# Layer-0 attention-value accumulation on the tensor engine spread over two schedule steps, with the copy and output steps of those blocks, and everything timed from them, moved to match

A Trainium2 kernel in raw Bass, reviewed for correctness before it was run.

## The reference

~~~python
import numpy as np
import jax
import jax.numpy as jnp
def _softmax(x, axis=-1):
    return jax.nn.softmax(x, axis=axis)
def _gelu(x):
    return jax.nn.gelu(x, approximate=True)
def _silu(x):
    return jax.nn.silu(x)
def _sigmoid(x):
    return jax.nn.sigmoid(x)
def _layernorm(x, axis=-1, eps=1e-05):
    m = jnp.mean(x, axis=axis, keepdims=True)
    v = jnp.var(x, axis=axis, keepdims=True)
    return (x - m) / jnp.sqrt(v + eps)
def _scatter_add(tgt, idx, src, axis=0):
    return tgt.at[idx].add(src)
def _segment_sum(src, seg, n):
    return jax.ops.segment_sum(src, seg, n)
kernel_name = 'mk_flamingo_gated_d2_seqx_r8_46d15c'
def setup_inputs(seed: int=0):
    np.random.seed(seed)
    _w = jnp.asarray
    def _rec_inputs():
        import jax
        import jax.numpy as jnp
        _rk = jax.random.key(seed)
        x = 7.22e-05 + 1 * jax.random.normal(jax.random.fold_in(_rk, 1), (2, 256, 128), jnp.float32)
        _lenS = 256 - jax.random.randint(jax.random.fold_in(_rk, 7), (2,), 0, max(1, 256 // 4) + 1, jnp.int32)
        _lenS2 = 512 - jax.random.randint(jax.random.fold_in(_rk, 8), (2,), 0, max(1, 512 // 4) + 1, jnp.int32)
        _ctx_1024P = jax.random.normal(jax.random.fold_in(_rk, 11), (2, 16, 128), jnp.float32)
        _ctx_1024c = jax.random.dirichlet(jax.random.fold_in(_rk, 511), 0.3 * jnp.ones((16,), jnp.float32), (2, 512))
        _ctx_1024t = jnp.einsum('bsk,bkd->bsd', _ctx_1024c, _ctx_1024P)
        _ctx_1024t = _ctx_1024t * jax.lax.rsqrt(jnp.mean(jnp.square(_ctx_1024t)) + 1e-12) * 0.953939
        ctx_1024 = 4.13588e-05 + 0.999923 * (_ctx_1024t + 0.3 * jax.random.normal(jax.random.fold_in(_rk, 611), (2, 512, 128), jnp.float32))
        _validS = jnp.arange(256)[None, :] < _lenS[:, None]
        _validS2 = jnp.arange(512)[None, :] < _lenS2[:, None]
        _causal = jnp.tril(jnp.ones((256, 256), dtype=bool))
        mask_1x1xSxS2_bk0 = jnp.logical_not(jnp.broadcast_to(_validS2[0:1, None, None, :], (1, 1, 256, 512)))
        mask_BxSxS2_bk1 = jnp.broadcast_to(_validS2[:, None, :], (2, 256, 512))
        _g = jax.random.normal(jax.random.fold_in(_rk, 9001), (2, 2), jnp.float32)
        _g = jnp.sign(_g) * jnp.maximum(jnp.abs(_g), 1.0) + (_g == 0) * 1.0
        g_xattn = _g[0]
        g_ffn = _g[1]
        return (x, ctx_1024, mask_1x1xSxS2_bk0, mask_BxSxS2_bk1, g_xattn, g_ffn)
    x, ctx_1024, mask_1x1xSxS2_bk0, mask_BxSxS2_bk1, g_xattn, g_ffn = _rec_inputs()
    def _L0_xattn_setup():
        import jax, jax.numpy as jnp
        import numpy as np
        import math
        EMBED_DIM = 128
        NUM_HEADS = 16
        HEAD_DIM = EMBED_DIM // NUM_HEADS
        B, S = (4, 256)
        key = jax.random.key(seed)
        ks = jax.random.split(key, 7)
        std = math.sqrt(2.0 / EMBED_DIM)
        inp = {'query': jax.random.normal(ks[0], (B, S, EMBED_DIM), dtype=jnp.float32), 'key': jax.random.normal(ks[1], (B, S, EMBED_DIM), dtype=jnp.float32), 'value': jax.random.normal(ks[2], (B, S, EMBED_DIM), dtype=jnp.float32), 'Wq': jax.random.normal(ks[3], (EMBED_DIM, EMBED_DIM), dtype=jnp.float32) * std, 'bq': jnp.zeros((EMBED_DIM,), dtype=jnp.float32), 'Wk': jax.random.normal(ks[4], (EMBED_DIM, EMBED_DIM), dtype=jnp.float32) * std, 'bk': jnp.zeros((EMBED_DIM,), dtype=jnp.float32), 'Wv': jax.random.normal(ks[5], (EMBED_DIM, EMBED_DIM), dtype=jnp.float32) * std, 'bv': jnp.zeros((EMBED_DIM,), dtype=jnp.float32), 'Wo': jax.random.normal(ks[6], (EMBED_DIM, EMBED_DIM), dtype=jnp.float32) * std, 'bo': jnp.zeros((EMBED_DIM,), dtype=jnp.float32), 'mask': jnp.tril(jnp.ones((S, S), dtype=bool))[None, None, :, :]}
        return inp
    _L0_xattn_all = _L0_xattn_setup()
    _L0_xattn_in = {k: v for k, v in _L0_xattn_all.items() if k in ('Wq', 'bq', 'Wk', 'bk', 'Wv', 'bv', 'Wo', 'bo')}
    del _L0_xattn_all
    def _L0_ffn_setup():
        import jax, jax.numpy as jnp
        import numpy as np
        IN_FEATURES = 128
        ACT_BITS = 4
        def _hadamard(size: int) -> np.ndarray:
            h = np.array([[1.0]], dtype=np.float64)
            while h.shape[0] < size:
                h = np.block([[h, h], [h, -h]])
            return (h / np.sqrt(size)).astype(np.float32)
        def _quantize_activations(x, bits=ACT_BITS):
            pos = 2 ** (bits - 1) - 1
            neg = 2 ** (bits - 1)
            scale = jnp.clip(jnp.max(jnp.abs(jax.lax.stop_gradient(x)), axis=-1, keepdims=True), 1e-05) / pos
            q = jnp.clip(jnp.round(x / scale), -neg, pos) * scale
            return x + jax.lax.stop_gradient(q - x)
        def _ternary_quantize_ste(w):
            scale = jnp.clip(jnp.mean(jnp.abs(jax.lax.stop_gradient(w)), axis=1, keepdims=True), 1e-05)
            n = w / scale
            tern = jnp.where(n > 0.5, 1.0, jnp.where(n < -0.5, -1.0, 0.0))
            q = tern * scale
            return w + jax.lax.stop_gradient(q - w)
        key = jax.random.key(seed)
        k1, k2 = jax.random.split(key)
        x = jax.random.normal(k1, (8, 1024, IN_FEATURES), dtype=jnp.float32)
        bound = 1.0 / np.sqrt(IN_FEATURES)
        weight = jax.random.uniform(k2, (128, IN_FEATURES), dtype=jnp.float32, minval=-bound, maxval=bound)
        return {'x': x, 'weight': weight}
    _L0_ffn_all = _L0_ffn_setup()
    _L0_ffn_in = {k: v for k, v in _L0_ffn_all.items() if k in ('weight',)}
    del _L0_ffn_all
    def _L1_xattn_setup():
        import jax, jax.numpy as jnp
        import numpy as np
        D_MODEL = 128
        NUM_HEADS = 16
        D_K = 64
        D_V = 64
        B, L = (2, 256)
        key = jax.random.key(seed)
        ks = jax.random.split(key, 12)
        std_qk = np.sqrt(2.0 / (D_MODEL + D_K)).astype(np.float32)
        std_v = np.sqrt(2.0 / (D_MODEL + D_V)).astype(np.float32)
        return {'input_Q': jax.random.normal(ks[0], (B, L, D_MODEL), jnp.float32), 'input_K': jax.random.normal(ks[1], (B, L, D_MODEL), jnp.float32), 'input_V': jax.random.normal(ks[2], (B, L, D_MODEL), jnp.float32), 'attn_mask': jax.random.randint(ks[3], (B, L, L), 0, 2).astype(jnp.bool_), 'W_Q': std_qk * jax.random.normal(ks[4], (NUM_HEADS * D_K, D_MODEL), jnp.float32), 'b_Q': jnp.zeros((NUM_HEADS * D_K,), jnp.float32), 'W_K': std_qk * jax.random.normal(ks[5], (NUM_HEADS * D_K, D_MODEL), jnp.float32), 'b_K': jnp.zeros((NUM_HEADS * D_K,), jnp.float32), 'W_V': std_v * jax.random.normal(ks[6], (NUM_HEADS * D_V, D_MODEL), jnp.float32), 'b_V': jnp.zeros((NUM_HEADS * D_V,), jnp.float32), 'W_out': std_v * jax.random.normal(ks[7], (D_MODEL, NUM_HEADS * D_V), jnp.float32), 'b_out': jnp.zeros((D_MODEL,), jnp.float32)}
    _L1_xattn_all = _L1_xattn_setup()
    _L1_xattn_in = {k: v for k, v in _L1_xattn_all.items() if k in ('W_Q', 'b_Q', 'W_K', 'b_K', 'W_V', 'b_V', 'W_out', 'b_out')}
    del _L1_xattn_all
    def _L1_ffn_setup():
        import jax, jax.numpy as jnp
        import numpy as np
        TOP_K = 4
        CAP_FACTOR = 4
        def swiglu(x, w1, w2, w3):
            return jax.nn.silu(x @ w1) * (x @ w3) @ w2
        key = jax.random.key(seed)
        ks = jax.random.split(key, 8)
        B, S, D, H, E = (2, 256, 128, 64, 32)
        Hs = 2 * H
        sd = lambda *sh: 1.0 / np.sqrt(sh[-2])
        x = jax.random.normal(ks[0], (B, S, D), dtype=jnp.float32)
        Wg = jax.random.normal(ks[1], (D, E), dtype=jnp.float32) * (1.0 / np.sqrt(D))
        W1 = jax.random.normal(ks[2], (E, D, H), dtype=jnp.float32) * (1.0 / np.sqrt(D))
        W3 = jax.random.normal(ks[3], (E, D, H), dtype=jnp.float32) * (1.0 / np.sqrt(D))
        W2 = jax.random.normal(ks[4], (E, H, D), dtype=jnp.float32) * (1.0 / np.sqrt(H))
        Ws1 = jax.random.normal(ks[5], (D, Hs), dtype=jnp.float32) * (1.0 / np.sqrt(D))
        Ws3 = jax.random.normal(ks[6], (D, Hs), dtype=jnp.float32) * (1.0 / np.sqrt(D))
        Ws2 = jax.random.normal(ks[7], (Hs, D), dtype=jnp.float32) * (1.0 / np.sqrt(Hs))
        return {'x': x, 'Wg': Wg, 'W1': W1, 'W2': W2, 'W3': W3, 'Ws1': Ws1, 'Ws2': Ws2, 'Ws3': Ws3}
    _L1_ffn_all = _L1_ffn_setup()
    _L1_ffn_in = {k: v for k, v in _L1_ffn_all.items() if k in ('Wg', 'W1', 'W2', 'W3', 'Ws1', 'Ws2', 'Ws3')}
    del _L1_ffn_all
    return {'x': x, 'ctx_1024': ctx_1024, 'mask_1x1xSxS2_bk0': mask_1x1xSxS2_bk0, 'mask_BxSxS2_bk1': mask_BxSxS2_bk1, 'g_xattn': g_xattn, 'g_ffn': g_ffn, 'L0_xattn_Wq': _L0_xattn_in['Wq'], 'L0_xattn_bq': _L0_xattn_in['bq'], 'L0_xattn_Wk': _L0_xattn_in['Wk'], 'L0_xattn_bk': _L0_xattn_in['bk'], 'L0_xattn_Wv': _L0_xattn_in['Wv'], 'L0_xattn_bv': _L0_xattn_in['bv'], 'L0_xattn_Wo': _L0_xattn_in['Wo'], 'L0_xattn_bo': _L0_xattn_in['bo'], 'L0_ffn_weight': _L0_ffn_in['weight'], 'L1_xattn_W_Q': _L1_xattn_in['W_Q'], 'L1_xattn_b_Q': _L1_xattn_in['b_Q'], 'L1_xattn_W_K': _L1_xattn_in['W_K'], 'L1_xattn_b_K': _L1_xattn_in['b_K'], 'L1_xattn_W_V': _L1_xattn_in['W_V'], 'L1_xattn_b_V': _L1_xattn_in['b_V'], 'L1_xattn_W_out': _L1_xattn_in['W_out'], 'L1_xattn_b_out': _L1_xattn_in['b_out'], 'L1_ffn_Wg': _L1_ffn_in['Wg'], 'L1_ffn_W1': _L1_ffn_in['W1'], 'L1_ffn_W2': _L1_ffn_in['W2'], 'L1_ffn_W3': _L1_ffn_in['W3'], 'L1_ffn_Ws1': _L1_ffn_in['Ws1'], 'L1_ffn_Ws2': _L1_ffn_in['Ws2'], 'L1_ffn_Ws3': _L1_ffn_in['Ws3']}
def reference(x, ctx_1024, mask_1x1xSxS2_bk0, mask_BxSxS2_bk1, g_xattn, g_ffn, L0_xattn_Wq, L0_xattn_bq, L0_xattn_Wk, L0_xattn_bk, L0_xattn_Wv, L0_xattn_bv, L0_xattn_Wo, L0_xattn_bo, L0_ffn_weight, L1_xattn_W_Q, L1_xattn_b_Q, L1_xattn_W_K, L1_xattn_b_K, L1_xattn_W_V, L1_xattn_b_V, L1_xattn_W_out, L1_xattn_b_out, L1_ffn_Wg, L1_ffn_W1, L1_ffn_W2, L1_ffn_W3, L1_ffn_Ws1, L1_ffn_Ws2, L1_ffn_Ws3):
    import jax
    import jax.numpy as jnp
    def _L0_xattn_ref(query, key, value, Wq, bq, Wk, bk, Wv, bv, Wo, bo, mask):
        import jax, jax.numpy as jnp
        import numpy as np
        import math
        EMBED_DIM = 128
        NUM_HEADS = 16
        HEAD_DIM = EMBED_DIM // NUM_HEADS
        B, S = (4, 256)
        Bt, St, E = query.shape
        H, D = (NUM_HEADS, HEAD_DIM)
        q = (query @ Wq.T + bq).reshape(Bt, St, H, D).transpose(0, 2, 1, 3)
        k = (key @ Wk.T + bk).reshape(Bt, -1, H, D).transpose(0, 2, 1, 3)
        v = (value @ Wv.T + bv).reshape(Bt, -1, H, D).transpose(0, 2, 1, 3)
        scores = jnp.einsum('bhqd,bhkd->bhqk', q, k) / math.sqrt(D)
        neg_inf = jnp.asarray(jnp.finfo(scores.dtype).min, scores.dtype)
        scores = jnp.where(mask, scores, neg_inf)
        attention = jax.nn.softmax(scores, axis=-1)
        out = jnp.einsum('bhqk,bhkd->bhqd', attention, v)
        out = out.transpose(0, 2, 1, 3).reshape(Bt, St, E)
        return out @ Wo.T + bo
    def _L0_ffn_ref(x, weight):
        import jax, jax.numpy as jnp
        import numpy as np
        IN_FEATURES = 128
        ACT_BITS = 4
        def _hadamard(size: int) -> np.ndarray:
            h = np.array([[1.0]], dtype=np.float64)
            while h.shape[0] < size:
                h = np.block([[h, h], [h, -h]])
            return (h / np.sqrt(size)).astype(np.float32)
        def _quantize_activations(x, bits=ACT_BITS):
            pos = 2 ** (bits - 1) - 1
            neg = 2 ** (bits - 1)
            scale = jnp.clip(jnp.max(jnp.abs(jax.lax.stop_gradient(x)), axis=-1, keepdims=True), 1e-05) / pos
            q = jnp.clip(jnp.round(x / scale), -neg, pos) * scale
            return x + jax.lax.stop_gradient(q - x)
        def _ternary_quantize_ste(w):
            scale = jnp.clip(jnp.mean(jnp.abs(jax.lax.stop_gradient(w)), axis=1, keepdims=True), 1e-05)
            n = w / scale
            tern = jnp.where(n > 0.5, 1.0, jnp.where(n < -0.5, -1.0, 0.0))
            q = tern * scale
            return w + jax.lax.stop_gradient(q - w)
        H = jnp.asarray(_hadamard(IN_FEATURES))
        xh = x @ H
        xq = _quantize_activations(xh)
        wq = _ternary_quantize_ste(weight)
        return jnp.einsum('bsi,oi->bso', xq, wq)
    def _L1_xattn_ref(input_Q, input_K, input_V, attn_mask, W_Q, b_Q, W_K, b_K, W_V, b_V, W_out, b_out):
        import jax, jax.numpy as jnp
        import numpy as np
        D_MODEL = 128
        NUM_HEADS = 16
        D_K = 64
        D_V = 64
        B, L = (2, 256)
        batch = input_Q.shape[0]
        Q = (input_Q @ W_Q.T + b_Q).reshape(batch, -1, NUM_HEADS, D_K).transpose(0, 2, 1, 3)
        K = (input_K @ W_K.T + b_K).reshape(batch, -1, NUM_HEADS, D_K).transpose(0, 2, 1, 3)
        V = (input_V @ W_V.T + b_V).reshape(batch, -1, NUM_HEADS, D_V).transpose(0, 2, 1, 3)
        scores = jnp.einsum('bhqd,bhkd->bhqk', Q, K) / np.sqrt(D_K).astype(np.float32)
        scores = jnp.where(attn_mask[:, None, :, :], jnp.float32(-10000.0), scores)
        attn = jax.nn.softmax(scores, axis=-1)
        out = jnp.einsum('bhqk,bhkd->bhqd', attn, V)
        out = out.transpose(0, 2, 1, 3).reshape(batch, -1, NUM_HEADS * D_V)
        return out @ W_out.T + b_out
    def _L1_ffn_ref(x, Wg, W1, W2, W3, Ws1, Ws2, Ws3):
        import jax, jax.numpy as jnp
        import numpy as np
        TOP_K = 4
        CAP_FACTOR = 4
        def swiglu(x, w1, w2, w3):
            return jax.nn.silu(x @ w1) * (x @ w3) @ w2
        B, S, D = x.shape
        E = Wg.shape[1]
        T = B * S
        xf = x.reshape(T, D)
        scores = jax.nn.softmax(xf @ Wg, axis=-1)
        weights, indices = jax.lax.top_k(scores, TOP_K)
        P = T * TOP_K
        pair_expert = indices.reshape(-1)
        pair_token = jnp.repeat(jnp.arange(T), TOP_K)
        pair_weight = weights.reshape(-1).astype(xf.dtype)
        C = CAP_FACTOR * P // E
        y = jnp.zeros_like(xf)
        for e in range(E):
            pos = jnp.nonzero(pair_expert == e, size=C, fill_value=P)[0]
            valid = pos < P
            safe = jnp.minimum(pos, P - 1)
            tok = jnp.where(valid, pair_token[safe], 0)
            w = jnp.where(valid, pair_weight[safe], 0.0)
            xg = xf[tok]
            out = swiglu(xg, W1[e], W2[e], W3[e]) * w[:, None]
            y = y.at[tok].add(out)
        z = swiglu(xf, Ws1, Ws2, Ws3)
        return (y + z).reshape(B, S, D)
    x = x + jnp.tanh(g_xattn[0]) * _L0_xattn_ref(_layernorm(x, axis=-1), ctx_1024, ctx_1024, L0_xattn_Wq, L0_xattn_bq, L0_xattn_Wk, L0_xattn_bk, L0_xattn_Wv, L0_xattn_bv, L0_xattn_Wo, L0_xattn_bo, mask_1x1xSxS2_bk0)
    x = x + jnp.tanh(g_ffn[0]) * _L0_ffn_ref(_layernorm(x, axis=-1), L0_ffn_weight)
    x = x + jnp.tanh(g_xattn[1]) * _L1_xattn_ref(_layernorm(x, axis=-1), ctx_1024, ctx_1024, mask_BxSxS2_bk1, L1_xattn_W_Q, L1_xattn_b_Q, L1_xattn_W_K, L1_xattn_b_K, L1_xattn_W_V, L1_xattn_b_V, L1_xattn_W_out, L1_xattn_b_out)
    x = x + jnp.tanh(g_ffn[1]) * _L1_ffn_ref(_layernorm(x, axis=-1), L1_ffn_Wg, L1_ffn_W1, L1_ffn_W2, L1_ffn_W3, L1_ffn_Ws1, L1_ffn_Ws2, L1_ffn_Ws3)
    return x
_drawn_inputs = setup_inputs
def setup_inputs(seed=0):
    import zlib
    import numpy as np
    out = dict(_drawn_inputs(seed))
    spreads = {'g_ffn': (-1.0, 0.6),
     'L0_xattn_bq': (0.0, 0.1),
     'L0_xattn_bk': (0.0, 0.8),
     'L0_xattn_bv': (0.0, 0.1),
     'L0_xattn_bo': (0.0, 0.1),
     'L1_xattn_b_Q': (0.0, 0.1),
     'L1_xattn_b_K': (0.0, 0.8),
     'L1_xattn_b_V': (0.0, 0.1),
     'L1_xattn_b_out': (0.0, 0.1)}
    factors = {}
    for name, (base, spread) in spreads.items():
        noise = np.random.default_rng([zlib.crc32(name.encode()), seed]).standard_normal(out[name].shape)
        drawn = base * np.exp(spread * noise) if base else spread * noise
        out[name] = jnp.asarray(drawn.astype(out[name].dtype))
    for name, factor in factors.items():
        out[name] = (out[name] * factor).astype(out[name].dtype)
    return out
~~~

## The kernel before

This version passed the check below.

Parts that the change does not touch are left out, as marked.

~~~python
import concourse.bass as bass
from concourse import mybir
from contextlib import ExitStack
F32 = mybir.dt.float32
F32R = mybir.dt.float32r
BF16 = mybir.dt.bfloat16
U8 = mybir.dt.uint8
ALU = mybir.AluOpType
ACT = mybir.ActivationFunctionType
X = mybir.AxisListType.X
P = 128
B, SQ, SK = 2, 256, 512
TOK = B * SQ
NT = TOK // P
NC = B * SK // P
NQ = SQ // P
NK = SK // P
LN_EPS = 1e-5
COL, NCOLS = {}, 0
for _name, _n in (("bq0", 1), ("bk0", 1), ("bq00", 1), ("bk00", 1), ("bq1", 8), ("bk1", 8), ("gates", 4), ("lo_k", 1), ("lo_q", 1),
                  ("neg_half", 4), ("bv0", 1), ("bv1", 8)):
    COL[_name], NCOLS = slice(NCOLS, NCOLS + _n), NCOLS + _n
FAR = 1.7e38
EXPERTS, HID, TOP = 32, 64, 4
CAP = 4 * TOK * TOP // EXPERTS
PAIRS = EXPERTS // 2
HALVES = PAIRS + 1
LEAD = 6
NS, NP, NCOL = 3, 6, 8
NV = 4
NV1 = 3
NKQ = 3
class Block:
    def __init__(self, m, layer, b, g, first):
        self.m, self.layer, self.b, self.g, self.first = m, layer, b, g, first
        self.heads, self.width, self.depth = ((4, 32, 8), (2, 64, 64))[layer]
        self.groups = (4, 8)[layer]
        self.units = self.heads * NQ
        self.end = first + self.units
        last = layer == 1 and b == B - 1 and g == self.groups - 1
        self.mix_at = self.end + (1 if last else (2, 3)[layer])
        late = layer == 1 and b == B - 1 and g >= self.groups - 2
        self.copy_at = self.mix_at + (2 if layer == 1 and not late else 1)
        self.out_at = self.copy_at + (0 if last else 1)
def make_blocks():
    blocks, first = [], 0
    for layer in range(2):
        for b in range(B):
            for g in range((4, 8)[layer]):
                blocks.append(Block(len(blocks), layer, b, g, first))
                first = blocks[-1].end
    return blocks
BLOCKS = make_blocks()
TOTAL = BLOCKS[-1].end
EXPERTS_AT = TOTAL - 1
QUADS = PAIRS // 2
STEPS = QUADS + 1
LN01_AT = 6
L1_AT = BLOCKS[8].first
Y_DONE = {(k.layer, k.b): k.out_at + 1 for k in BLOCKS if k.g == k.groups - 1}
LATE_JOBS = {"ln": 7, "logits": 8, "rank": 14, "turn_gate": 15}
LATE_ROUTER = {3: (0, 1), 5: (3,), 9: (6,), 10: (8, 9, 10), 13: (12,)}
HIDDEN_AT = {e: (e,) for e in range(2 * STEPS)}
HIDDEN_AT.update({STEPS: (), STEPS + 1: (STEPS,), STEPS + 2: (STEPS + 1,), STEPS + 3: (STEPS + 2, STEPS + 3)})
def make_plan():
    before = [("k", 0), ("kn", 0), ("ln", 0, 0), ("q", 0), ("qn", 0)]
    plan = {1: [("v0", 0)]}
    for k in BLOCKS[8:]:
        early = 1 if k.m == 10 else 0
        plan.setdefault(k.first - early - (13 if k.g or k.b else 15), []).append(("k", k.m))
        plan.setdefault(k.first - early - (11 if k.g or k.b else 12), []).append(("q", k.m))
    for n, name in enumerate(("kn", "qn", "v0")):
        plan.setdefault(LN01_AT + 7 + n, []).append((name, 1))
    for two in range(8):
        for half in range(2):
            plan.setdefault(BLOCKS[8 + 2 * two].first - 4 + 4 * half, []).append(("v1", two, half))
    plan.setdefault(18, []).append(("turn_fw",))
    plan.setdefault(LN01_AT + 5, []).append(("ln", 0, 1))
    for k in (BLOCKS[3], BLOCKS[7]):
        plan.setdefault(k.out_at, []).append(("out", k.b))
    for b in range(B):
        for o, job in ((1, ("turn_x", b)), (3, ("rotate", b)), (7, ("turn_xq", b)), (9, ("ffn", b)),
                       (14, ("ln", 2, b))):
            plan.setdefault(Y_DONE[0, b] + o, []).append(job)
    after = {}
    for o, name in ((4, "ln"), (6, "logits"), (12, "rank"), (14, "turn_gate")):
        for b in range(B):
            job = (name, 3, b) if name == "ln" else (name, b)
            if b:
                after.setdefault(LATE_JOBS[name], []).append(job)
            else:
                plan.setdefault(Y_DONE[1, b] + o, []).append(job)
    order = before + [j for t in sorted(plan) for j in plan[t]] + [j for o in sorted(after) for j in after[o]]
    number = {j: n for n, j in enumerate(order)}
    last = [j for o in after for j in after[o]]
    place, count = {}, [0, 0, 0]
    for j in order:
        i = 2 if j == ("logits", 1) else 1 if j in last else number[j] % 2
        place[j] = (i, count[i])
        count[i] += 1
    highs, count = {}, 0
    for j in order:
        if j[0] in ("k", "q", "kn", "qn"):
            count += 1
            highs[j] = count
    after = {o: tuple(js) for o, js in after.items()}
    return before, plan, after, number, place, highs
BEFORE, PLAN, AFTER, NUMBER, PLACE, HIGHS = make_plan()
MORE_ON_ACT = (36, 46, 48, 68, 70, 78, 80, 102, 110, 112)
GATE_SLOTS = 4
RING = 3
LAG = 3
WEIGHTS_AT = dict(zip((88, 90, 92, 94, 96, 98, 106, 107, 109, 110, 112, 113, 115, 116, 118, 119, 122, 123, 124, 125, 126, 127), range(22)))
WEIGHTS_LATER = {0: (22,), 1: (23, 24), 2: (25, 26)}
def on_act(u):
    return u % 2 == 1 or u in MORE_ON_ACT
SPLIT_AT = dict(zip((22, 32, 42, 49, 54, 58, 62, 66, 70, 74, 77, 80),
                    [("ctx", 0), ("ctx", 1)] + [("w1", g) for g in range(8)] + [("ctx", 2), ("ctx", 3)]))
EXPERT_PIECES = (slice(0, 6), slice(6, 12), slice(12, HALVES))
PIECES_FROM = 14
VALUES_AT = {4: (0, (0, 1, 2, 3)), 20: (1, (0,)), 22: (1, (1,)), 29: (1, (2,)), 37: (1, (3,))}
def mixes(k):
    return k.b + 1 if k.layer == 0 else k.m - 5
def turns_of_stack0(m):
    return m // 4 + (1 if m % 4 else 0)
def turns_of_stack(m):
    return (m - 8) // NKQ + 1
def turn_home(u):
    return u % 3 if u < L1_AT else u % 2
def copies_before(i, u):
    return (u - i + 2) // 3
def unit(u):
    k = [k for k in BLOCKS if k.first <= u < k.end][0]
    return (k, *divmod(u - k.first, NQ))
def build(nc, a, out):
    ctx = ExitStack()
    with ctx:
        def sb(name, shape, dt=F32):
            return ctx.enter_context(nc.sbuf_tensor(name, shape, dt))
        def sem(name):
            return ctx.enter_context(nc.semaphore(name))
        bank = [ctx.enter_context(nc.psum_tensor(f"bank{i}", [P, 512], F32)) for i in range(8)]
        score_bank = bank[0:2]
        turn_bank = bank[2:4]
        mix_bank, y_bank = bank[4], bank[7]
        turn_bank0 = [bank[2], bank[3], bank[7]]
        job_banks = bank[5:8]
        u_bank, v_bank, moe_bank = (bank[0], bank[2]), (bank[1], bank[3], bank[5]), (bank[4], bank[7])
        ident = sb("ident", [P, P])
        had = sb("had", [P, P])
        cols = sb("cols", [P, NCOLS])
        lo_k, lo_q = cols[:, COL["lo_k"]], cols[:, COL["lo_q"]]
        gates = cols[:, COL["gates"]]
        bq00, bk00 = cols[:, COL["bq00"]], cols[:, COL["bk00"]]
        bq0, bk0, bv0, bq1, bk1, bv1 = (cols[:, COL[n]] for n in ("bq0", "bk0", "bv0", "bq1", "bk1", "bv1"))
        neg_half = cols[:, COL["neg_half"]]
        tanh_g = sb("tanh_g", [P, 4])
        warm = sb("warm", [P, 1])
# ... lines 159 to 172 left out
        rsum = sb("rsum", [P, NCOL])
        probsT = sb("probsT", [P, 2, 4, NK, SQ])
        mixT = sb("mixT", [P, 2, SQ])
        val1 = sb("val1", [P, NV1, NK, 2 * P])
        val = val1[:, 1:3, :, :].rearrange("p n k c -> p (n k c)").rearrange("p (n k c) -> p n k c", n=NV, k=NK)
        shared = sb("shared", [P, 2816])
        w00T = shared[:, 0:256].rearrange("p (i c) -> p i c", i=2)
        w0T = shared[:, 256:768].rearrange("p (i c) -> p i c", i=4)
        mask0 = shared[:, 768:1280].bitcast(BF16).rearrange("p (t k) -> p t k", t=NQ)
        ctxT = shared[:, 1280:2304]
        v_flat = shared[:, 2304:2816].rearrange("p (k c) -> p k c", k=NK)
        we3 = shared[:, 0:HALVES * P].rearrange("p (e c) -> p e c", e=HALVES)
        parts = sb("parts", [P, 6144], F32R)
        q0 = parts[:, 0:4096].rearrange("p (g h q) -> p g h q", g=4, h=4)
        k0 = parts[:, 4096:6144].rearrange("p (g k) -> p g k", g=4)
        w1_late = parts[:, 0:3072].rearrange("p (g n i c) -> p g n i c", g=4, n=2, i=3)
        minus_bq0 = sb("minus_bq0", [P, 1])
        minus_bk0 = sb("minus_bk0", [P, 1])
# ... lines 191 to 244 left out
        ctx_flat = ctx_parts[:, :, :].rearrange("p n c -> p (n c)")
        homes = [t[:, c:c + 512] for t, begin, end in ((parts, 3072, 6144), (early, 0, 3072), (low_flat, 0, 1024), (query_flat, 0, 1024),
                                                       (parts, 0, 3072), (ctx_flat, 0, 2048)) for c in range(begin, end, 512)]
        def expert_step(low, which, d):
            if d < QUADS:
# ... lines 250 to 275 left out
        copied0 = [sem(f"copied0_{i}") for i in range(3)]
        mixed = sem("mixed")
        mix_copied = sem("mix_copied")
        projected_out = sem("projected_out")
# ... lines 280 to 316 left out
        BY_DVE, BY_POOL = ((0, 0), (3, 1)), ((0, 1), (2, 0), (2, 1), (3, 0))
        LN = {(0, 0): 0, (0, 1): 1, (1, 0): 2, (2, 0): 3, (1, 1): 4, (2, 1): 5, (3, 0): 6, (3, 1): 7}
# ... lines 319 to 324 left out
        def jobs_done(groups):
            return 1 + max(n for j, n in NUMBER.items() if (j[0] in ("k", "q") and j[1] - 16 in groups)
                           or (j[0] == "v1" and 2 * j[1] - 8 in groups))
        def freed(job):
            return job_free[PLACE[job][0]], PLACE[job][1] + 1
        staged_k = nc.dram_tensor("staged_k", (B, P, 4, SK), F32R, kind="Internal").ap()
        staged_gate = nc.dram_tensor("staged_gate", (B, PAIRS, 2, SQ), F32, kind="Internal").ap()
        staged_q = nc.dram_tensor("staged_q", (B, P, 4, SQ), F32R, kind="Internal").ap()
        block = ctx.enter_context(nc.Block())
        @block.sync
        def _(sp):
# ... lines 336 to 404 left out
            for t in sorted(PLAN):
                for j in PLAN[t]:
                    if j[0] in ("k", "q") and BLOCKS[j[1]].layer == 1:
                        (stack_k if j[0] == "k" else stack_q)(BLOCKS[j[1]])
                        n = j[1] - PIECES_FROM
                        if j[0] == "q" and 0 <= n < 9:
                            w, name, part = (we1, we3, we2)[n % 3], ("we1", "we3", "we2")[n % 3], EXPERT_PIECES[n // 3]
                            sp.wait_ge(job_done, NUMBER["out", B - 1] + 1)
# ... lines 413 to 439 left out
        def _(pool):
            late = [0]
            def publish_late(ins):
                late[0] += 1
                ins.then_inc(late_ready, 1)
                pool.wait_ge(late_ready, late[0])
            def rstd_of(n, b):
                pool.wait_ge(var_ready, LN[n, b] + 1)
# ... lines 448 to 510 left out
            def values(b, g):
                if b:
                    pool.wait_ge(mixed, g + 1)
                pool.wait_ge(*freed(("v0", b)))
                cols_of = [x[:, :, :].rearrange("p k (h j c) -> p k h j c", h=4, j=4)[:, :, :, g, :] for x in (val[:, g, :, :], v_flat)]
# ... lines 516 to 526 left out
            for t in range(-LEAD, TOTAL):
# ... lines 528 to 553 left out
                if t == Y_DONE[1, 0] + 2:
                    rstd_of(3, 0)
                if t >= 12 and t % 2 == 0 and t < 12 + 2 * B * NQ:
                    pool.wait_ge(ld["m1"], 16)
                    b, i = divmod((t - 12) // 2, NQ)
# ... lines 559 to 573 left out
        def _(act):
# ... lines 575 to 586 left out
            def copy_turned(u):
                k, h, qt = unit(u)
                act.wait_ge(turned, u + 1)
                if k.m >= 2:
                    act.wait_ge(mixed, k.m - 1)
                i = turn_home(u)
                act.activation(probsT[:, k.m % 2, h, :, qt * P:qt * P + P],
                               (turn_bank if k.layer else turn_bank0)[i][:, :].rearrange("p (k q) -> p k q", q=P),
                               ACT.Copy).then_inc((copied if k.layer else copied0)[i], 1)
            def mix_copy(k):
                n = mixes(k)
                act.wait_ge(mixed, k.m + 1)
                if n in (3, 4):
                    act.wait_ge(job_done, NUMBER["out", n - 3] + 1)
# ... lines 601 to 665 left out
            def attend(t):
                for k in BLOCKS:
                    if t == k.copy_at and (k.layer or k.g == 3):
                        mix_copy(k)
                for j in PLAN.get(t - 1, ()):
                    job(j)
                if 0 <= t + LEAD - 2 < TOTAL:
                    exp(t + LEAD - 2)
                if 0 <= t - 1 < TOTAL and on_act(t - 1):
                    copy_turned(t - 1)
            for t in range(-LEAD, EXPERTS_AT):
# ... lines 677 to 690 left out
            for b in range(B):
                for p in range(HALVES):
                    e, n = b * STEPS + p // 2, b * HALVES + p
                    if b == 0 and p % 2 == 0:
                        attend(EXPERTS_AT + p)
                        attend(EXPERTS_AT + p + 1)
                    for j in AFTER.get(n - 1, ()):
                        if j not in (("ln", 3, 1), ("logits", 1)):
                            job(j)
                    if p % 2 == 0:
# ... lines 701 to 716 left out
        def _(dve):
# ... lines 718 to 764 left out
            def copy_turned(u):
                k, h, qt = unit(u)
                dve.wait_ge(turned, u + 1)
                if k.m >= 2:
                    dve.wait_ge(mixed, k.m - 1)
                i = turn_home(u)
                dve.tensor_copy(probsT[:, k.m % 2, h, :, qt * P:qt * P + P],
                                (turn_bank if k.layer else turn_bank0)[i][:, :]
                                .rearrange("p (k q) -> p k q", q=P)).then_inc((copied if k.layer else copied0)[i], 1)
            def job(j):
                name, n = j[0], NUMBER[j]
                job_bank, free = job_banks[PLACE[j][0]], job_free[PLACE[j][0]]
                if name == "v0":
                    dve.wait_ge(job_done, n + 1)
                    if j[1]:
                        dve.wait_ge(val_ready, 4)
                    dve.tensor_copy(v_flat, job_bank[:, :].rearrange("p (k c) -> p k c", k=NK)).then_inc(free, 1)
                elif name in ("kn", "qn"):
                    dve.wait_ge(high_ready, HIGHS[j])
# ... lines 784 to 789 left out
                elif name == "v1":
                    two, half = j[1:]
                    dve.wait_ge(job_done, n + 1)
                    if two >= 1:
                        dve.wait_ge(mixed, 8 if two < NV1 else 8 + 2 * (two - NV1 + 1))
                    dve.tensor_copy(val1[:, two % NV1, 2 * half:2 * half + 2, :],
                                    job_bank[:, :].rearrange("p (k c) -> p k c", k=2)).then_inc(free, 1)
                elif name == "ln" and j[1] >= 2:
                    dve.wait_ge(x1_high_ready, 2 * (j[1] - 2) + j[2] + 1)
                    c = slice(j[2] * SQ, (j[2] + 1) * SQ)
# ... lines 800 to 888 left out
            def router(b, o):
# ... lines 890 to 892 left out
                if o == 1:
                    ln_stats(3, b)
                if o == 3 and b:
                    ln_norm(3, b)
                if o == 7 - b:
# ... lines 898 to 948 left out
            for t in range(-LEAD, EXPERTS_AT):
# ... lines 950 to 955 left out
                for j in PLAN.get(t - 1, ()):
                    job(j)
                if 0 <= t - 1 < TOTAL and not on_act(t - 1):
                    copy_turned(t - 1)
                if t == LN01_AT:
# ... lines 961 to 985 left out
            for b in range(B):
                for p in range(HALVES):
# ... lines 988 to 991 left out
                    for o in LATE_ROUTER.get(n, ()):
                        router(1, o)
                    if p % 2 or p == PAIRS:
                        multiply(e)
                        for done in HIDDEN_AT[e]:
                            hidden(done)
                    if b == 0:
                        t = EXPERTS_AT + p
                        if 0 <= t - 1 < TOTAL and not on_act(t - 1):
                            copy_turned(t - 1)
                    if n == HALVES + 9:
# ... lines 1003 to 1012 left out
        def _(pe):
# ... lines 1014 to 1021 left out
            def job(j):
# ... lines 1023 to 1038 left out
                            ins = three(job_bank[:, :], high, low, ctx_high[:, c], ctx_low[:, c])
                        ins.then_inc(job_done, 1)
                        return
                    pe.wait_ge(ld["w00"], 16)
                    if name == "q":
                        pe.wait_ge(*freed(("ln", 0, 0)))
                        ins = pe.matmul(job_bank[:, 0:SQ], w00T[:, 0, :], xnT[:, 0, 0:SQ], start=True, stop=True)
                    else:
                        pe.wait_ge(ld["ctx0"], 16)
                        ins = pe.matmul(job_bank[:, :], w00T[:, 1, :], ctxT[:, 0:SK], start=True, stop=True)
                elif name == "kn":
                    pe.wait_ge(ld["w0"], 16)
                    pe.wait_ge(ld[f"ctx{j[1]}"], 16)
                    ins = pe.matmul(job_bank[:, :], w0T[:, 1, :], ctxT[:, j[1] * SK:j[1] * SK + SK], start=True, stop=True)
                elif name == "qn":
                    pe.wait_ge(*freed(("ln", 0, j[1])))
                    ins = pe.matmul(job_bank[:, 0:SQ], w0T[:, 0, :], xnT[:, 0, j[1] * SQ:j[1] * SQ + SQ], start=True, stop=True)
                elif name == "v0":
                    pe.wait_ge(ld["w0v"], 16)
                    for i in range(NK):
                        c = (j[1] * NK + i) * P
                        ins = pe.matmul(job_bank[:, i * P:i * P + P], ctxT[:, c:c + P], w0T[:, 2, :], start=True, stop=True)
                elif name == "v1":
                    two, half = j[1:]
                    b, g = divmod(2 * two, 8)
                    pe.wait_ge(w1_split, g + 2)
                    pe.wait_ge(ctx_split, 2 * b + 2)
                    for i in range(2):
                        c = (b * NK + 2 * half + i) * P
                        ins = three(job_bank[:, i * SQ:(i + 1) * SQ], ctx_high[:, c:c + P], ctx_low[:, c:c + P],
                                    w1_values(0, g), w1_values(1, g))
                elif name == "ln":
                    pe.wait_ge(*normed_rows(*j[1:]))
                    ins = turn_tiles(job_bank, [xn[:, t, :] for t in ln_tiles(*j[1:])])
                elif name == "out":
                    pe.wait_ge(mix_copied, j[1] + 1)
                    for t in range(NQ):
                        ins = pe.matmul(job_bank[:, t * P:t * P + P], mixT[:, (j[1] + 1) % 2, t * P:t * P + P], w0T[:, 3, :],
                                        start=True, stop=True)
                elif name == "turn_x":
                    pe.wait_ge(*freed(("out", j[1])))
                    ins = turn_tiles(job_bank, [x_sb[:, t, :] for t in ln_tiles(1, j[1])])
                elif name == "rotate":
                    pe.wait_ge(ld["had"], 16)
                    pe.wait_ge(*freed(("turn_x", j[1])))
                    b = j[1]
                    for t in range(NQ):
                        c = b * SQ + t * P
                        ins = pe.matmul(job_bank[:, t * P:t * P + P], xnT[:, 1, c:c + P], had[:, :], start=True, stop=True)
                elif name == "turn_xq":
                    pe.wait_ge(xq_ready, NQ * (j[1] + 1))
                    ins = turn_tiles(job_bank, [xq[:, t, :] for t in range(NQ)])
                elif name == "turn_fw":
                    pe.wait_ge(fw_ready, 1)
                    ins = turn_tiles(job_bank, [fq[:, :]])
                elif name == "ffn":
                    pe.wait_ge(*freed(("turn_fw",)))
                    pe.wait_ge(*freed(("turn_xq", j[1])))
                    for t in range(NQ):
                        ins = pe.matmul(job_bank[:, t * P:t * P + P], xqT[:, t * P:t * P + P], fwT[:, :], start=True, stop=True)
                elif name == "logits":
                    pe.wait_ge(ld["wg"], 16)
                    pe.wait_ge(half_done, 2 * j[1] + 1)
                    if j[1]:
                        pe.wait_ge(y_used, 2)
                    for t in range(NQ):
                        c = j[1] * SQ + t * P
                        ins = pe.matmul(job_bank[:, t * EXPERTS:(t + 1) * EXPERTS], xnT[:, 0, c:c + P], wg[:, :],
                                        start=True, stop=True)
                elif name == "rank":
                    pe.wait_ge(sel_ready, j[1] + 1)
                    for i in range(NQ):
                        t = j[1] * NQ + i
                        for s in range(t + 1):
                            ins = pe.matmul(job_bank[:, i * EXPERTS:(i + 1) * EXPERTS],
                                            (before_b if s == t else ones_b)[:, :], sel_b[:, s, :],
                                            start=(s == 0), stop=(s == t))
                else:
                    pe.wait_ge(wgt_ready, j[1] + 1)
                    ins = turn_tiles(job_bank, [wgt[:, t, :] for t in range(NQ)], rows=EXPERTS)
                ins.then_inc(job_done, 1)
            def scores(u):
                k, h, qt = unit(u)
                dst = score_bank[u % 2][:, :]
                i, q = k.m % 2, slice(qt * P, qt * P + P)
                if u >= 2:
                    pe.wait_ge(maxed, u - 1)
                if k.layer == 0:
                    if k.m == 0:
                        pe.wait_ge(*freed(("k", 0)))
                        if h < 3:
                            pe.wait_ge(q0_ready, h + 1)
                        else:
                            pe.wait_ge(*freed(("q", 0)))
                    else:
                        pe.wait_ge(stacked0[k.m % 4], 80 * turns_of_stack0(k.m))
                    pe.matmul(dst, q0[:, k.m % 4, h, q], k0[:, k.m % 4, :], start=True, stop=True).then_inc(scored, 1)
                else:
                    pe.wait_ge(late_ready, 6)
                    s = k.m % NKQ
                    pe.wait_ge(k_stacked[s], 64 * turns_of_stack(k.m))
                    pe.wait_ge(q_stacked[s], 64 * turns_of_stack(k.m))
                    pe.matmul(dst, q1_high[:, s, h, q], k1_high[:, s, :], start=True, stop=False)
                    pe.matmul(dst, q1_both[:, s, h, q], k1_both[:, s, h, :], start=False, stop=True).then_inc(scored, 1)
            def turn(u):
                pe.wait_ge(normed, u + 1)
                i = turn_home(u)
                if u < L1_AT:
                    if u >= 3:
                        pe.wait_ge(copied0[i], u // 3)
                elif u < L1_AT + 2:
                    pe.wait_ge(copied0[i], copies_before(i, L1_AT))
                else:
                    pe.wait_ge(copied[i], (u - L1_AT) // 2)
                turn_tiles((turn_bank0 if u < L1_AT else turn_bank)[i], [probs[:, u % NP, n * P:n * P + P] for n in range(NK)]).then_inc(turned, 1)
            def mix(k):
                if k.layer:
                    for i in range(2):
                        pe.wait_ge(copied[i], (k.end - L1_AT) // 2)
                else:
                    for i in range(3):
                        pe.wait_ge(copied0[i], copies_before(i, k.end))
                if k.layer == 0:
                    pe.wait_ge(val_ready, k.m + 1)
                    v = val[:, k.g, :, :]
                    first, last = k.g == 0, k.g == k.groups - 1
                else:
                    two, odd = divmod(k.m - 8, 2)
                    for half in range(2):
                        pe.wait_ge(*freed(("v1", two, half)))
                    v = val1[:, two % NV1, :, odd * P:odd * P + P]
                    first = last = True
                if first and k.m:
                    pe.wait_ge(mix_copied, mixes(k) - 1)
                w = k.width
                for i in range(NK):
                    for h in range(k.heads):
                        ins = pe.matmul(mix_bank[w * h:w * h + w, 0:SQ], v[:, i, w * h:w * h + w],
                                        probsT[:, k.m % 2, h, i, :], start=(first and i == 0), stop=(last and i == NK - 1))
                ins.then_inc(mixed, 1)
            def project_out(k):
                n = mixes(k)
                pe.wait_ge(mix_copied, n)
                if k.g == 0:
                    pe.wait_ge(ld["bo1"], 32)
                    if k.b:
                        pe.wait_ge(y_used, 1)
                    else:
                        pe.wait_ge(copied0[2], copies_before(2, L1_AT))
                for t in range(NQ):
                    c = k.b * SQ + t * P
                    ins = pe.matmul(y_bank[:, c:c + P], mixT[:, n % 2, t * P:t * P + P],
                                    w1_out[:, k.g, :], start=(k.g == 0 and t == 0),
                                    stop=(k.g == k.groups - 1), skip_group_check=True)
                ins.then_inc(projected_out, 1)
            def keep_busy(n):
                for _ in range(n):
                    pe.matmul(mix_bank[:, 0:SQ], val[:, 0, 0, :], val[:, 0, 0:2, :], start=True, stop=True)
            pe.wait_ge(late_ready, 1)
            keep_busy(4)
            for j in BEFORE:
                if j[0] == "ln":
                    pe.wait_ge(ld["ident"], 16)
                job(j)
                keep_busy({"kn": 1, "ln": 1, "qn": 2}.get(j[0], 0))
            def attend(t):
                if 0 <= t + LEAD < TOTAL:
                    scores(t + LEAD)
                for j in PLAN.get(t, ()):
                    job(j)
                for k in BLOCKS:
                    if t == k.mix_at:
                        mix(k)
                    if t == k.out_at and k.layer:
                        project_out(k)
                if 0 <= t < TOTAL:
                    turn(t)
            for t in range(-LEAD, EXPERTS_AT):
                attend(t)
                if t < -1:
                    keep_busy(1)
            def up(e, which, out, ready):
                b, d = divmod(e, STEPS)
                c = slice(b * SQ, b * SQ + SQ)
                if b == 0:
                    pe.wait_ge(weights_split, 3 * d + which + 1)
                if which == 0 and e >= 2:
                    pe.wait_ge(silu_ready, e - 1)
                if which == 1 and e >= 3:
                    pe.wait_ge(hid_ready, e - 2)
                for i, p in enumerate(range(2 * d, min(2 * d + 2, HALVES))):
                    ins = three(out[e % len(out)][:, i * SQ:(i + 1) * SQ], expert_part(0, which, p), expert_part(1, which, p),
                                x1_high[:, c], x1_low[:, c])
                ins.then_inc(ready, 1)
            def down(e):
                b, d = divmod(e, STEPS)
                if e == 0:
                    pe.wait_ge(mix_copied, mixes(BLOCKS[-1]))
                if d == 0 and b:
                    pe.wait_ge(*freed(("logits", 1)))
                if b == 0:
                    pe.wait_ge(weights_split, 3 * d + 3)
                pe.wait_ge(high_hid_ready, e + 1)
                pe.wait_ge(*((low_hid_ready, e + 1) if e < 2 * STEPS - 2 else (last_low_ready, e + 3 - 2 * STEPS)))
                y = moe_bank[b][:, 0:SQ]
                for i, p in enumerate(range(2 * d, min(2 * d + 2, HALVES))):
                    high, low = (hid[:, e % RING, i * SQ:(i + 1) * SQ] for hid in (hid_high, hid_low))
                    w_high, w_low = expert_part(0, 2, p), expert_part(1, 2, p)
                    pe.matmul(y, w_high, high, start=(p == 0), stop=False, skip_group_check=True)
                    pe.matmul(y, w_low, high, start=False, stop=False, skip_group_check=True)
                    ins = pe.matmul(y, w_high, low, start=False, stop=(p == PAIRS), skip_group_check=True)
                ins.then_inc(down_done, 1)
            def turn_y(b):
                pe.wait_ge(yT_ready, b + 1)
                if b:
                    pe.wait_ge(y_used, 3)
                turn_tiles(moe_bank[0], [tmp[:, t, :] for t in range(NQ)]).then_inc(y_turned, 1)
            for b in range(B):
                for p in range(HALVES):
                    e, n = b * STEPS + p // 2, b * HALVES + p
                    if b == 0:
                        attend(EXPERTS_AT + p)
                    if n == 0:
                        pe.wait_ge(maxed, TOTAL)
                        pe.wait_ge(*freed(("ln", 3, 0)))
                    if n == 2:
                        pe.wait_ge(copied[0], (TOTAL - L1_AT) // 2)
                    if n == 3:
                        pe.wait_ge(copied[1], (TOTAL - L1_AT) // 2)
                    if p % 2 == 0:
                        up(e, 0, u_bank, u_ready)
                    if p % 2 or p == PAIRS:
                        up(e, 1, v_bank, v_ready)
                        for done in HIDDEN_AT.get(e - LAG, ()):
                            down(done)
                    if n == HALVES + 9:
                        turn_y(0)
                    for j in AFTER.get(n, ()):
                        if j == ("ln", 3, 1):
                            pe.wait_ge(*freed(("logits", 0)))
                        job(j)
            for e in range(2 * STEPS - LAG, 2 * STEPS):
                for done in HIDDEN_AT[e]:
                    down(done)
            turn_y(1)
def lay_out(inputs, np):
    f = {n: np.asarray(v) for n, v in inputs.items()}
    new = {}
    new["x"] = f["x"].reshape(NT, P, P).transpose(1, 0, 2)
    new["ctxT"] = f["ctx_1024"].reshape(B * SK, P).T
    new["mask0"] = f["mask_1x1xSxS2_bk0"].reshape(NQ, P, SK).transpose(1, 0, 2)
    new["mask1"] = f["mask_BxSxS2_bk1"].reshape(B, NQ, P, SK).transpose(2, 0, 1, 3)
    w00T = np.empty((P, 2, P), np.float32)
    for i, n in enumerate(("L0_xattn_Wq", "L0_xattn_Wk")):
        w00T[:, i, :] = np.repeat(f[n][0:32].T, 4, axis=1)
    new["w00T"] = w00T
    w0T = np.empty((P, 4, P), np.float32)
    w0T[:, 0, :] = f["L0_xattn_Wq"].T
    w0T[:, 1, :] = f["L0_xattn_Wk"].T
    w0T[:, 2, :] = f["L0_xattn_Wv"].reshape(4, 4, 8, P).transpose(3, 1, 0, 2).reshape(P, P)
    w0T[:, 3, :] = f["L0_xattn_Wo"].reshape(P, 4, 4, 8).transpose(2, 1, 3, 0).reshape(P, P)
    new["w0T"] = w0T
    w1 = np.empty((P, 8, 3, P), np.float32)
    for i, n in enumerate(("L1_xattn_W_Q", "L1_xattn_W_K", "L1_xattn_W_V")):
        w1[:, :, i, :] = f[n].reshape(8, P, P).transpose(2, 0, 1)
    new["w1"] = w1.reshape(P, 8 * 3 * P)
    new["w1_out"] = f["L1_xattn_W_out"].reshape(P, 8, P).transpose(2, 1, 0)
    for n, w, shared in (("we1", "L1_ffn_W1", "L1_ffn_Ws1"), ("we3", "L1_ffn_W3", "L1_ffn_Ws3")):
        pairs = f[w].reshape(PAIRS, 2, P, HID).transpose(2, 0, 1, 3).reshape(P, PAIRS, P)
        new[n] = np.concatenate([pairs, f[shared][:, None, :]], 1)
    pairs = f["L1_ffn_W2"].reshape(PAIRS, P, P).transpose(1, 0, 2)
    new["we2"] = np.concatenate([pairs, f["L1_ffn_Ws2"][:, None, :]], 1)
    cols = np.zeros((P, NCOLS), np.float32)
    for n, w in (("bq0", "L0_xattn_bq"), ("bk0", "L0_xattn_bk")):
        cols[:, COL[n]] = f[w].reshape(P, 1)
        cols[:, COL[n + "0"]] = np.repeat(f[w][0:32], 4)[:, None]
    for n, w in (("bq1", "L1_xattn_b_Q"), ("bk1", "L1_xattn_b_K")):
        cols[:, COL[n]] = f[w].reshape(8, P).T
    cols[:, COL["bv0"]] = f["L0_xattn_bv"].reshape(4, 4, 8).transpose(1, 0, 2).reshape(P, 1)
    cols[:, COL["bv1"]] = f["L1_xattn_b_V"].reshape(8, P).T
    cols[:, COL["gates"]] = np.concatenate([f["g_xattn"], f["g_ffn"]])
    row = np.arange(P)
    cols[:, COL["lo_k"]] = np.where(row % 2, -1.0, 0.0)[:, None]
    cols[:, COL["lo_q"]] = np.where(row // 2 % 2, -1.0, 0.0)[:, None]
    cols[:, COL["neg_half"]] = -0.5
    new["cols"] = cols
    new["ident"] = np.eye(P, dtype=np.float32)
    had = np.array([[1.0]])
# ... lines 1327 to 1332 left out
def kernel(**inputs):
# ... lines 1334 to 1339 left out
    def give(name, array):
        arrays[f"in_{name}"] = array
        args[name] = nc.dram_tensor(f"in_{name}", array.shape, _mybir.dt.from_np(array.dtype), kind="ExternalInput").ap()
    for name, array in lay_out(inputs, _np).items():
        give(name, _np.ascontiguousarray(array))
    out = nc.dram_tensor("out_0", (2, 256, 128), _mybir.dt.float32, kind="ExternalOutput").ap()
# ... lines 1346 to 1349 left out
~~~

## The change

In layer 0 the 16 attention-value matmuls of a block were issued in one burst, which delayed the score and transpose work behind them. The change issues them in two halves, key tiles 0–1 at `mix_at` and key tiles 2–3 one step later, and raises `mixed` only after the second half. `copy_at` for layer 0 moves one step later so that the copy of the finished sum keeps its distance from the last matmul. `out_at`, `Y_DONE` and the jobs derived from them follow automatically, and layer 1 keeps its single burst.

~~~diff
--- before.py
+++ after.py
@@ -39,9 +39,9 @@
         self.end = first + self.units
         last = layer == 1 and b == B - 1 and g == self.groups - 1
         self.mix_at = self.end + (1 if last else (2, 3)[layer])
         late = layer == 1 and b == B - 1 and g >= self.groups - 2
-        self.copy_at = self.mix_at + (2 if layer == 1 and not late else 1)
+        self.copy_at = self.mix_at + (2 if layer == 0 or not late else 1)
         self.out_at = self.copy_at + (0 if last else 1)
 def make_blocks():
     blocks, first = [], 0
     for layer in range(2):
@@ -1150,9 +1150,9 @@
                     pe.wait_ge(copied0[i], copies_before(i, L1_AT))
                 else:
                     pe.wait_ge(copied[i], (u - L1_AT) // 2)
                 turn_tiles((turn_bank0 if u < L1_AT else turn_bank)[i], [probs[:, u % NP, n * P:n * P + P] for n in range(NK)]).then_inc(turned, 1)
-            def mix(k):
+            def mix(k, parts):
                 if k.layer:
                     for i in range(2):
                         pe.wait_ge(copied[i], (k.end - L1_AT) // 2)
                 else:
@@ -1170,13 +1170,14 @@
                     first = last = True
                 if first and k.m:
                     pe.wait_ge(mix_copied, mixes(k) - 1)
                 w = k.width
-                for i in range(NK):
+                for i in parts:
                     for h in range(k.heads):
                         ins = pe.matmul(mix_bank[w * h:w * h + w, 0:SQ], v[:, i, w * h:w * h + w],
                                         probsT[:, k.m % 2, h, i, :], start=(first and i == 0), stop=(last and i == NK - 1))
-                ins.then_inc(mixed, 1)
+                if NK - 1 in parts:
+                    ins.then_inc(mixed, 1)
             def project_out(k):
                 n = mixes(k)
                 pe.wait_ge(mix_copied, n)
                 if k.g == 0:
@@ -1206,10 +1207,14 @@
                     scores(t + LEAD)
                 for j in PLAN.get(t, ()):
                     job(j)
                 for k in BLOCKS:
-                    if t == k.mix_at:
-                        mix(k)
+                    if k.layer == 0:
+                        for half in range(2):
+                            if t == k.mix_at + half:
+                                mix(k, (2 * half, 2 * half + 1))
+                    elif t == k.mix_at:
+                        mix(k, range(NK))
                     if t == k.out_at and k.layer:
                         project_out(k)
                 if 0 <= t < TOTAL:
                     turn(t)
~~~

## The check

The check is the build for the chip, then a run in the instruction-level simulator with its race detector on. The run must end, and the outputs must be finite and agree with the reference within bounds. The ways it can end:

A. it passes
B. a data race: two accesses to the same memory (SBUF, PSUM or DRAM) that nothing orders, a PSUM bank conflict among them
C. a semaphore race: a wait that different increments can meet, or an increment or clear that is not ordered with a wait and can change what the wait sees
D. deadlock or hang: instructions wait on each other for ever, whether the build finds the cycle, the simulator stops, or the run times out
E. NaN or inf turns up in an output or on the way
F. wrong values: finite, but they differ from the reference by more than the check allows
G. a read of memory that was never written or still holds another tile's data, or an access out of bounds
H. the build refuses the kernel: no space, an operand or instruction that the hardware rules do not allow, or a check of the builder such as low-precision accumulation
I. the chip stops the program with an error

## The review, before the run

**The split itself.** `mix(k, parts)` runs on PE at `k.mix_at` and `k.mix_at + 1`.
- `mix_bank` is bank 4. Between the halves PE issues scores (banks 0–1), jobs (banks 5–7) and transposes (banks 2, 3, 7), so nothing else writes bank 4.
- `start=(first and i == 0)` falls only in half 0, and `stop=(last and i == NK - 1)` only in half 1. Each head writes its own 32-partition quadrant.
- `mixed` still rises once per block, through `if NK - 1 in parts`. Repeating the waits in half 1 is harmless.

**Readers of `mixed`.**
- Block 7 ends at 64, so its halves run at 66 and 67. The first layer-1 mix is at 71, so the two never interleave.
- `copy_turned` for block 9 (unit 68) needs `mixed >= 8`, which PE issues at 67, before `turn(68)`. `probsT` stays protected.
- `values(1, 3)` at pool step 37 needs `mixed >= 4`, which is issued at 35.
- The `v1` copies into the slots shared with `val` wait for `mixed >= 8`. Their first PE job is at 68.

**Copy and output.** `mix_copy` for blocks 3 and 7 is at 36 and 68, one step after half 1. `("out", b)` is at 37 and 69 and waits for `mix_copied`. Reuse of `mixT` for n = 3 and 4 is still gated on `job_done` of the `out` jobs. The layer-1 values of `copy_at` are unchanged: `layer == 0 or not late` still gives 2 for ordinary blocks and 1 for late ones.

**Plan order (least trust).** `out_at` feeds `Y_DONE`, and `make_plan` merges jobs at offsets from `Y_DONE` with layer-1 `k`/`q` jobs at offsets from `k.first`. The latter did not move. For batch 0:
- Block 3 has end 32, `mix_at` 34, `copy_at` 36 (was 35), `out_at` 37 (was 36) and `Y_DONE[0, 0]` 38 (was 37).
- `(14, ("ln", 2, b))` puts `("ln", 2, 0)` at 52 (was 51).
- Block 8 has first 64, g = 0, b = 0 and `early` 0, so `("q", 8)` is at 64 − 12 = 52, unchanged.

The two jobs now share step 52. The list for a step keeps insertion order, and the `for k in BLOCKS[8:]` loop runs before the `Y_DONE` loop. `PLAN[52]` is therefore `("q", 8)` followed by `("ln", 2, 0)`. Before the change, the layernorm transpose was at 51 and came first.

`("q", 8)` is the layer-1 query projection of batch 0. Its moving operand is the normalised residual turned by `("ln", 2, 0)`. ACT and DVE write the split copies of that residual when they consume the ln job: the DVE branch waits on `x1_high_ready` at `2 * (j[1] - 2) + j[2] + 1`.

The PE lines for this q job are left out. The earlier version passed the race detector, so PE must wait there on a semaphore raised after the ln job is evacuated. PE runs jobs in order with `for j in PLAN.get(t, ())`. It would block in q on a result that only its own next job can start. ACT and DVE walk the same list: ACT would wait for q's `job_done`, and DVE for the `high_ready` that ACT raises after it. No other increment can release the wait.

Batch 1 keeps its order: ln at 84, `("q", 16)` at 96 − 11 = 85. The other shifted jobs (`turn_x`, `rotate`, `turn_xq`, `ffn`) keep their order among themselves. `NUMBER`, `PLACE` and `HIGHS` are recomputed from the new order and stay consistent with it.

**Other classes.** Shapes, dtypes and allocations are unchanged, so a refusal or an out-of-bounds access is unlikely. The arithmetic order within each accumulation is unchanged. If q had no such wait, the result would be a race or a stale read, but a passing predecessor makes that improbable.

Chances: A 4%, B 3%, C 1%, D 88%, E 0.5%, F 1%, G 1.5%, H 1%, I 0%.

Forecast: D

## The result

The version deadlocked.

~~~text
DeadlockException: Deadlock detected!
simulate(): machine quiescent with 23 timeline(s) still parked — deadlock:
  core 0 I-1350: parked on SemWait { wait: SyncWait { sync_type: semaphore, id: 146, ant_name: Some("job_done"), wait_mode: sem_ge_imm, wait_value: Some(18), wait_reg: None }, receive_overhead_ns: 4 }
  core 0 I-144: parked on SemWait { wait: SyncWait { sync_type: semaphore, id: 148, ant_name: Some("job_free1"), wait_mode: sem_ge_imm, wait_value: Some(9), wait_reg: None }, receive_overhead_ns: 0 }
  core 0 I-2550: parked on SemWait { wait: SyncWait { sync_type: semaphore, id: 151, ant_name: Some("high_ready"), wait_mode: sem_ge_imm, wait_value: Some(8), wait_reg: None }, receive_overhead_ns: 11 }
  core 0 I-4200: parked on DeviceAcquire { device: Engine { engine: PE, component: WAIT_STAGE }, role: OTHER, parts: DeviceParts { mask: 65535, mode: 0 } }
  core 0 I-4200: parked on SemWait { wait: SyncWait { sync_type: semaphore, id: 147, ant_name: Some("job_free0"), wait_mode: sem_ge_imm, wait_value: Some(10), wait_reg: None }, receive_overhead_ns: 29 }
  core 0 I-4201: parked on DeviceAcquire { device: Engine { engine: PE, component: WAIT_STAGE }, role: OTHER, parts: DeviceParts { mask: 65535, mode: 0 } }
  core 0 I-4202: parked on DeviceAcquire { device: Engine { engine: PE, component: WAIT_STAGE }, role: OTHER, parts: DeviceParts { mask: 65535, mode: 0 } }
  core 0 I-4204: parked on DeviceAcquire { device: Engine { engine: PE, component: WAIT_STAGE }, role: OTHER, parts: DeviceParts { mask: 65535, mode: 0 } }
  core 0 I-637: parked on SemWait { wait: SyncWait { sync_type: semaphore, id: 135, ant_name: Some("recipped"), wait_mode: sem_ge_imm, wait_value: Some(58), wait_reg: None }, receive_overhead_ns: 35 }
  core 0 I-639: parked on DeviceAcquire { device: Engine { engine: Pool, component: WAIT_STAGE }, role: OTHER, parts: DeviceParts { mask: 65535, mode: 0 } }
  core 0 I-641: parked on DeviceAcquire { device: Engine { engine: Pool, component: WAIT_STAGE }, role: OTHER, parts: DeviceParts { mask: 65535, mode: 0 } }
  core 0 I-643: parked on DeviceAcquire { device: Engine { engine: Pool, component: WAIT_STAGE }, role: OTHER, parts: DeviceParts { mask: 65535, mode: 0 } }
  core 0 I-645: parked on DeviceAcquire { device: Engine { engine: Pool, component: WAIT_STAGE }, role: OTHER, parts: DeviceParts { mask: 65535, mode: 0 } }
  core 0 I-647: parked on DeviceAcquire { device: Engine { engine: Pool, component: WAIT_STAGE }, role: OTHER, parts: DeviceParts { mask: 65535, mode: 0 } }
[cut]
~~~

## The repair

A later version passed the same check. Against the failing version:

~~~diff
--- before.py
+++ after.py
@@ -34,19 +34,19 @@
     def __init__(self, m, layer, b, g, first):
         self.m, self.layer, self.b, self.g, self.first = m, layer, b, g, first
         self.heads, self.width, self.depth = ((4, 32, 8), (2, 64, 64))[layer]
         self.groups = (4, 8)[layer]
         self.units = self.heads * NQ
         self.end = first + self.units
         last = layer == 1 and b == B - 1 and g == self.groups - 1
         self.mix_at = self.end + (1 if last else (2, 3)[layer])
         late = layer == 1 and b == B - 1 and g >= self.groups - 2
-        self.copy_at = self.mix_at + (2 if layer == 0 or not late else 1)
+        self.copy_at = self.mix_at + (2 if layer == 1 and not late else 1)
         self.out_at = self.copy_at + (0 if last else 1)
 def make_blocks():
     blocks, first = [], 0
     for layer in range(2):
         for b in range(B):
             for g in range((4, 8)[layer]):
                 blocks.append(Block(len(blocks), layer, b, g, first))
                 first = blocks[-1].end
     return blocks
~~~

## Why

The fault is the `copy_at` line: `self.copy_at = self.mix_at + (2 if layer == 0 or not late else 1)`. It moves layer-0 copies one step later. Through `out_at` and `Y_DONE`, it also moves every job that `make_plan` places relative to `Y_DONE[0, b]`. The layer-1 `k` and `q` jobs are placed relative to `k.first` and stay where they were.

**The collision.** Block 3 has `end` 32 and `mix_at` 34.
- Before the change, `copy_at` was 35, `out_at` 36, `Y_DONE[0, 0]` 37, and `("ln", 2, 0)` was at 51.
- After it these are 36, 37, 38 and 52.
- `("q", 8)` is at `k.first - early - 12`, which is 64 − 0 − 12 = 52 in both versions.

The loop `for k in BLOCKS[8:]` appends before the loop that adds the `Y_DONE` jobs. `PLAN[52]` is therefore `("q", 8)` and then `("ln", 2, 0)`. The producer used to come one step earlier and now follows its consumer.

**The numbers in the message.** Counting `order` from 0:
- The five `BEFORE` jobs are 0–4, and `("v0", 0)` at step 1 is 5.
- `("ln", 0, 1)`, `("kn", 1)`, `("qn", 1)` and `("v0", 1)` at steps 11–15 are 6–9, and `("turn_fw",)` at 18 is 10.
- `("out", 0)`, `("turn_x", 0)`, `("rotate", 0)`, `("turn_xq", 0)` and `("ffn", 0)` at steps 37–47 are 11–15, and `("k", 8)` at 49 is 16.
- `("q", 8)` is 17 and `("ln", 2, 0)` is 18.

For these jobs `place[j]` puts even numbers in home 0 and odd ones in home 1. The message then reads:
- `job_free0` ≥ 10 (I-4200, PE) is `freed(("ln", 2, 0))`, because number 18 is the tenth job of home 0.
- `job_done` ≥ 18 is the completion of `("q", 8)`.
- `job_free1` ≥ 9 is `freed(("q", 8))`, the ninth job of home 1.
- `high_ready` ≥ 8 is `HIGHS["q", 8]`, the eighth of the `k`, `q`, `kn` and `qn` jobs.

**The cycle.** In PE's code order, `("q", 8)` comes first and holds the wait for `job_free0` ≥ 10. `("ln", 2, 0)` comes after it, and that increment depends on its result. ACT and DVE walk the same list, so the work for `("q", 8)` precedes the evacuation of `("ln", 2, 0)`. PE waits for the evacuation of a job it has not issued, and the consumers wait, directly or through `high_ready`, for `job_done` to reach 18, which PE cannot give. PE is not further on, at the next user of home 0: had `("q", 8)` and `("ln", 2, 0)` been issued, `job_done` would have passed 18.

**The repair.** It restores the one `copy_at` line. That puts `out_at` back to 36, `Y_DONE[0, 0]` to 37 and the layernorm transpose to 51, ahead of `("q", 8)`. This cures the cycle and does not merely silence the simulator.

The split in `mix(k, parts)` and the two-step loop in `attend` have nothing to do with the deadlock: the repaired version keeps them and passes. `mix_copy` now falls on the same step as the second half, and its `act.wait_ge(mixed, k.m + 1)` still orders it after the last matmul.

Moving the `("ln", 2, b)` offset from 14 to 13 would also restore the order in this arithmetic (not run).

**Not settled.** The PE lines of the layer-1 `q` job are left out, so its wait is read from the value 10. The message does not name the engines of the `job_done`, `job_free1` and `high_ready` waiters. The parked `recipped` wait was not traced, and the list is cut.

## On a chip

Yes, by the code a chip would hang as well: PE waits on a semaphore that only later work on its own queue can cause to rise. The Trainium skill's page "TensorE: Matmul & The Clock Gate" says matmuls start and finish in program order and that only weight loads may be pulled ahead, so the later transposes cannot overtake; its page "Debugging Trainium Hangs" lists unsatisfiable semaphore waits as a cause of hangs. No chip run is shown.

## The review in hindsight

The review was right in both letter and mechanism. The deciding step was to follow `copy_at` through `out_at` and `Y_DONE` into `make_plan` with numbers, and to notice that the `q` jobs hang on `k.first` and did not move. That gave the tie at step 52, and the order of the two appending loops settled which job comes first.

It could not see the wait in the `q` job. It inferred one from the fact that the earlier version had passed the race detector, and the parked `job_free0` ≥ 10 now bears this out. It also predicted that a consumer would wait for `job_done` of `("q", 8)`, which is the printed value 18.

It cleared the split of `mix` on the grounds of bank 4, the start and stop flags and the single `mixed` increment. The repaired run, which keeps the split, agrees with that.

## What to carry to other kernels

When a schedule places jobs relative to different anchors, a change to one anchor must be followed into the merged list, and each producer's step compared with its consumer's step in numbers. A tie within one step counts as an ordering, decided by which loop appends first. If one engine issues both jobs in list order and the consumer's wait holds that engine until the producer is done, putting the consumer first is a deadlock, however sound each semaphore count is by itself.
